# A change to a kernel

A Trainium2 kernel in raw Bass. Each change is traced through the code before it is run; then its result is given, and at the end why.

## The kernel

This version passes the check below. Parts that the changes do not touch are left out, as marked.

~~~python
import concourse.bass as bass
from concourse import mybir
from contextlib import ExitStack, contextmanager
F32 = mybir.dt.float32
F16 = mybir.dt.float16
I32 = mybir.dt.int32
ALU = mybir.AluOpType
ACT = mybir.ActivationFunctionType
AX = mybir.AxisListType
N, D, E_GNN = 625, 768, 20000
P, T = 125, 5
ET = E_GNN // P
KD = D // 128
HALF = D // 2
SLOPE, EPS = 0.2, 1e-5
ABSENT = -1e30
TRASH = N * N
G = 8
LAG_B, LAG_S = 2, 5
X, FF = 16, 1536
TOP = 3
KF = FF // 128
S = 128
SHARED = (N + S - 1) // S
MAXT = SHARED + (N * TOP + X * (S - 1)) // S
MINT = SHARED + (N * TOP + S - 1) // S
# ... lines 27 to 44 left out
def gnn_moe(nc, a, out):
    top = ExitStack()
    with top:
        def sb(name, shape, dt=F32, ctx=top):
            return ctx.enter_context(nc.sbuf_tensor(name, shape, dt))
        def dram(name, shape, dt=F32):
            return nc.dram_tensor(name, shape, dt, kind="Internal").ap()
        bank = [top.enter_context(nc.psum_tensor(f"bank{i}", [128, 512], F32)) for i in range(8)]
        x_rows = sb("x_rows", [P, T, D])
        ident = sb("ident", [128, 128])
        eps = sb("eps", [128, 1])
        before = sb("before", [P, P])
        ones = sb("ones", [P, P])
        slot_out = dram("slot_out", (NTAB * S, D))
        gnn = ExitStack()
        with gnn:
            graph_layers(nc, a, gnn, sb, dram, bank, x_rows, ident, eps, before, ones, slot_out)
        moe = ExitStack()
        with moe:
            mixture(nc, a, out, moe, sb, dram, bank, x_rows, ident, eps, before, ones, slot_out)
def row_stats(nc, chain, src, width, stats, mv):
    parts = width // (384 if width == D else 512)
    step = width // parts
    for c in range(parts):
        last = nc.vector.bn_stats(stats[:, c, :], src[:, c * step:(c + 1) * step])
        if c < parts - 1:
            last.then_inc(chain.sem, 1)
            chain.n += 1
    chain(last)
    chain(nc.vector.bn_aggr(mv, stats[:, 0:parts, :].rearrange("p c s -> p (c s)")))
def graph_layers(nc, a, gnn, sb, dram, bank, x_rows, ident, eps, before, ones, slot_out):
    def gb(name, shape, dt=F32):
        return sb(name, shape, dt, gnn)
    xn = gb("xn", [P, T, D])
    fs = gb("fs", [P, T, D])
    counts = gb("counts", [P, T, N])
    edge_idx = gb("edge_idx", [P, ET, 3], I32)
    end_f = gb("end_f", [P, 2, ET])
    src_iota = gb("src_iota", [P, N], F16)
    weights = gb("weights", [128, 2, KD, D])
    vecs = gb("vecs", [P, 5, D])
    attn_s = gb("attn_s", [P, 2, D])
    mv = gb("mv", [P, T, 2])
    stats = gb("stats", [P, 2, 6])
    std = gb("std", [P, T])
    rstd = gb("rstd", [P, T])
# ... lines 91 to 95 left out
    logit_tab = [dram(f"logit_tab{k}", (N * N + P, heads[k])) for k in range(2)]
    fs_tab = [dram(f"fs_tab{k}", (N, D + heads[k])) for k in range(2)]
    fd_tab = [dram(f"fd_tab{k}", (N, D + heads[k])) for k in range(2)]
    with stage(nc) as (prep, sem):
        absent = sb("absent", [128, N * 8], F32, prep)
# ... lines 101 to 112 left out
        with nc.Block() as block:
            @block.sync
            def _(sp):
                sp.dma_start(x_rows[:], a["x"].rearrange("(t p) d -> p t d", p=P)).then_inc(x_in, 16)
                sp.wait_ge(absent_ok, 1)
                tab0 = logit_tab[0][0:N * N, :].rearrange("(t p s) h -> t p (s h)", t=T, p=P)
                for t in range(T):
                    sp.dma_start(tab0[t], absent[0:P, :]).then_inc(tab_set, 16)
                sp.dma_start(logit_tab[1][0:N * N, :].rearrange("(p s) h -> p (s h)", p=P),
                             absent[0:P, 0:N * T]).then_inc(tab_set, 16)
                row = MINT * S
                blocks = 0
                while row < NTAB * S:
                    per = min(6, (NTAB * S - row) // 128)
                    sp.dma_start(slot_out[row:row + 128 * per, :].rearrange("(p r) d -> p (r d)", p=128),
                                 absent[:, 0:per * D]).then_inc(tab_set, 16)
# ... lines 129 to 132 left out
            def _(pool):
                nc.gpsimd.memset(absent[:], ABSENT).then_inc(absent_ok, 1)
                link = Chain(pool, pool_chain)
                link(nc.gpsimd.memset(ident[:], 0.0))
                link(nc.gpsimd.affine_select(out=ident[:], in_=ident[:], compare_op=ALU.not_equal, fill=1.0,
# ... lines 138 to 146 left out
                nc.gpsimd.iota(src_iota[:], pattern=[[1, N]], base=0, channel_multiplier=0,
                               allow_small_or_imprecise_dtypes=True).then_inc(const_ok, 1)
            @block.scalar
            def _(act):
# ... lines 151 to 154 left out
                nc.scalar.activation(std[:], mv[:, :, 1], ACT.Sqrt, bias=eps[0:P, :]).then_inc(prep_act, 1)
            @block.vector
            def _(dve):
# ... lines 158 to 161 left out
                link(nc.vector.scalar_tensor_tensor(out=key[:], in0=end_f[:, 1, :], scalar=float(N),
                                                    in1=end_f[:, 0, :], op0=ALU.mult, op1=ALU.add))
                dve.wait_ge(x_in, 16)
                for t in range(T):
                    row_stats(nc, link, x_rows[:, t, :], D, stats, mv[:, t, :])
# ... lines 167 to 169 left out
                link(nc.vector.reciprocal(rstd[:], std[:]))
                for t in range(T):
                    link(nc.vector.tensor_scalar(xn[:, t, :], x_rows[:, t, :], mv[:, t, 0:1], rstd[:, t:t + 1],
                                                 ALU.subtract, ALU.mult))
                with dve.Fori(0, ET // 8) as g:
# ... lines 175 to 177 left out
                    for b in range(2):
                        dve.wait_ge(keys_turned, 2 * g + b + 1)
                        for u in range(4):
                            last = nc.vector.scalar_tensor_tensor(
                                out=junk[:, u, :], in0=bank[b][0:P, u * P:(u + 1) * P],
                                scalar=key_col[:, b, u:u + 1], in1=later[:], op0=ALU.is_equal, op1=ALU.mult,
                                accum_out=repeats[:, bass.ds(g * 8 + 4 * b + u, 1)])
                            last.then_inc(keys_read, 1)
                            dve.wait_ge(keys_read, g * 8 + 4 * b + u + 1)
                link(nc.vector.tensor_scalar(repeats[:], repeats[:], 1.0, None, ALU.min))
                link(nc.vector.tensor_scalar(tmp[:], key[:], -1.0, trash[:, 0:1], ALU.mult, ALU.add))
                link(nc.vector.tensor_tensor(tmp[:], tmp[:], repeats[:], ALU.mult))
                link(nc.vector.tensor_tensor(tmp[:], tmp[:], key[:], ALU.add))
                link(nc.vector.tensor_copy(edge_idx[:, :, 2], tmp[:]))
            @block.tensor
            def _(pe):
                pe.wait_ge(const_ok, 1)
                with pe.Fori(0, ET // 8) as g:
                    for b in range(2):
                        pe.wait_ge(cols_ok, 2 * g + b + 1)
                        pe.wait_ge(keys_read, g * 8)
                        for u in range(4):
                            last = nc.tensor.transpose(bank[b][0:P, u * P:(u + 1) * P],
                                                       key_col[:, b, u:u + 1].to_broadcast([P, P]),
                                                       ident[0:P, 0:P])
                        last.then_inc(keys_turned, 1)
    for k in range(2):
        H = heads[k]
        HD = D // H
        Ws, Wd, bs, bd, attn, ln_w, ln_b = inputs(k)
        with stage(nc) as (project, sem):
            xT = sb(f"xT{k}", [128, KD, N], F32, project)
            table_rows = sb(f"table_rows{k}", [P, 4, D + H], F32, project)
            prod = sb(f"prod{k}", [P, D], F32, project)
            w_in = [sem(f"w_in{k}{c}") for c in range(2)]
            vec_in, turned, xT_ok = sem(f"vec_in{k}"), sem(f"turned{k}"), sem(f"xT_ok{k}")
            proj_ok, proj_read = sem(f"proj_ok{k}"), sem(f"proj_read{k}")
            tab_row_ok, tab_out, pchain = sem(f"tab_row_ok{k}"), [sem(f"tab_out{k}{u}") for u in range(4)], sem(f"pchain{k}")
            with nc.Block() as block:
                @block.sync
                def _(sp):
                    for c, w in enumerate((Ws, Wd)):
                        sp.dma_start(weights[:, c], w.rearrange("(k p) n -> p k n", p=128)).then_inc(w_in[c], 16)
                    for n in range(2 * T):
                        t, c = divmod(n, 2)
# ... lines 223 to 228 left out
                def _(act):
                    for c, v in enumerate((bs, bd, attn, ln_w, ln_b)):
                        flat = v if len(v.shape) == 1 else v.rearrange("h d -> (h d)")
                        act.dma_start(vecs[:, c, :], flat.partition_broadcast(P)).then_inc(vec_in, 16)
                    for n in range(2 * T):
                        act.wait_ge(turned, n + 1)
                        t, h = divmod(n, 2)
                        nc.scalar.copy(xT[:, 3 * h:3 * h + 3, t * P:(t + 1) * P],
                                       bank[4 + n % 4][:, 0:3 * P].rearrange("p (k n) -> p k n", k=3)).then_inc(xT_ok, 1)
                @block.tensor
                def _(pe):
                    for n in range(2 * T):
                        t, h = divmod(n, 2)
                        if n >= 4:
                            pe.wait_ge(xT_ok, n - 3)
                        for u in range(3):
                            c = 3 * h + u
                            last = nc.tensor.transpose(bank[4 + n % 4][:, u * P:(u + 1) * P],
                                                       xn[:, t, c * 128:(c + 1) * 128], ident[0:P, 0:P])
                        last.then_inc(turned, 1)
                    for n in range(2 * T):
                        t, c = divmod(n, 2)
# ... lines 251 to 254 left out
                        for h in range(2):
                            for kk in range(KD):
                                last = nc.tensor.matmul(bank[2 * (n % 2) + h][0:P, 0:HALF],
                                                        xT[:, kk, t * P:(t + 1) * P],
                                                        weights[:, c, kk, h * HALF:(h + 1) * HALF],
                                                        start=(kk == 0), stop=(kk == KD - 1))
                        last.then_inc(proj_ok, 1)
                @block.vector
                def _(dve):
                    link = Chain(dve, pchain)
                    dve.wait_ge(vec_in, 16 * 5)
                    link(nc.vector.tensor_scalar(attn_s[:, 0, :], vecs[:, 2, :], SLOPE, None, ALU.mult))
                    link(nc.vector.tensor_scalar(attn_s[:, 1, :], vecs[:, 2, :], 1.0 - SLOPE, None, ALU.mult))
                    for n in range(2 * T):
                        t, c = divmod(n, 2)
# ... lines 270 to 272 left out
                        for h in range(2):
                            last = nc.vector.tensor_tensor(table_rows[:, n % 4, h * HALF:(h + 1) * HALF],
                                                           bank[2 * (n % 2) + h][0:P, 0:HALF],
                                                           vecs[:, c, h * HALF:(h + 1) * HALF], ALU.add)
                            if h == 0:
                                link(last)
                        last.then_inc(proj_read, 1)
                        dve.wait_ge(proj_read, n + 1)
                        row = table_rows[:, n % 4, 0:D]
                        if c == 0:
                            link(nc.vector.tensor_copy(fs[:, t, :], row))
                        link(nc.vector.tensor_tensor(prod[:], row, attn_s[:, 0, :], ALU.mult))
                        nc.vector.tensor_reduce(table_rows[:, n % 4, D:D + H],
                                                prod[:].rearrange("p (h d) -> p h d", h=H),
                                                AX.X, ALU.add).then_inc(tab_row_ok, 1)
                        dve.wait_ge(tab_row_ok, n + 1)
        with stage(nc) as (edges, sem):
            z = sb(f"z{k}", [P, G, D + H], F32, edges)
            logit = sb(f"logit{k}", [P, G, H], F32, edges)
            idx = sb(f"idx{k}", [P, G, 3], I32, edges)
            relu = sb(f"relu{k}", [P, 2, D], F32, edges)
            part = sb(f"part{k}", [P, 2, H], F32, edges)
# ... lines 295 to 298 left out
            if k == 0:
                hot = sb("hot", [P, 2, 2, N], F16, edges)
                hot_ok, counted = sem("hot_ok"), sem("counted")
                REST = N - 512
            with nc.Block() as block:
                @block.gpsimd
                def _(pool):
# ... lines 306 to 317 left out
                    def add_destination(u, g):
                        pool.wait_ge(src_in[u], g * 16 + 16)
                        nc.gpsimd.sem_inc(go, 1)
                        nc.gpsimd.indirect_dma_start(
                            z[:, u, :], None, fd_tab[k],
                            bass.IndirectOffsetOnAxis(ap=idx[:, u, 1:2], axis=0),
                            compute_op=ALU.add).then_inc(sum_in[u], 16)
                    def scatter(u, n):
                        pool.wait_ge(logit_ok, n + 1)
                        pool.wait_ge(scattered, n * 16)
                        nc.gpsimd.sem_inc(go, 1)
                        nc.gpsimd.indirect_dma_start(
                            logit_tab[k], bass.IndirectOffsetOnAxis(ap=idx[:, u, 2:3], axis=0),
                            logit[:, u, :], None).then_inc(scattered, 16)
                    for u in range(G):
                        gather_source(u, u, 0, False)
                        if u >= LAG_B:
                            add_destination(u - LAG_B, 0)
                        if u >= LAG_S:
                            scatter(u - LAG_S, u - LAG_S)
                    with pool.Fori(1, ET // G) as g:
                        for u in range(G):
                            gather_source(u, g * G + u, g, True)
                            if u >= LAG_B:
                                add_destination(u - LAG_B, g)
                            else:
                                add_destination(u - LAG_B + G, g - 1)
                            scatter((u - LAG_S) % G, g * G + u - LAG_S)
                    for u in range(LAG_B):
                        add_destination(G - LAG_B + u, ET // G - 1)
                    for u in range(LAG_S):
                        scatter(G - LAG_S + u, ET - LAG_S + u)
                    pool.wait_ge(scattered, 16 * ET)
                @block.vector
                def _(dve):
                    def reduce_tile(u, n, g, again):
                        b = u % 2
                        if k == 0:
                            if again or u >= 2:
                                dve.wait_ge(counted, n - 1)
                            for c in range(2):
                                nc.vector.tensor_scalar(hot[:, b, c, :], src_iota[:], end_f[:, c, bass.ds(n, 1)],
                                                        None, ALU.is_equal).then_inc(hot_ok, 1)
                        dve.wait_ge(sum_in[u], g * 16 + 16)
                        if again:
                            dve.wait_ge(scattered, (n + 1 - G) * 16)
                        if H == 1:
                            nc.vector.scalar_tensor_tensor(out=relu[:, b, :], in0=z[:, u, 0:D], scalar=0.0,
                                                           in1=attn_s[:, 1, :], op0=ALU.max, op1=ALU.mult,
                                                           accum_out=part[:, b, :]).then_inc(part_ok, 1)
                        else:
                            nc.vector.scalar_tensor_tensor(out=relu[:, b, :], in0=z[:, u, 0:D], scalar=0.0,
                                                           in1=attn_s[:, 1, :], op0=ALU.max,
                                                           op1=ALU.mult).then_inc(relu_ok, 1)
                            dve.wait_ge(relu_ok, n + 1)
                            nc.vector.tensor_reduce(part[:, b, :], relu[:, b, :].rearrange("p (h d) -> p h d", h=H),
                                                    AX.X, ALU.add).then_inc(part_ok, 1)
                        dve.wait_ge(part_ok, n + 1)
                        nc.vector.tensor_tensor(logit[:, u, :], part[:, b, :], z[:, u, D:D + H],
                                                ALU.add).then_inc(logit_ok, 1)
                    for u in range(G):
                        reduce_tile(u, u, 0, False)
                    with dve.Fori(1, ET // G) as g:
                        for u in range(G):
                            reduce_tile(u, g * G + u, g, True)
                    if k == 0:
                        dve.wait_ge(counted, ET)
                        for t in range(T):
                            nc.vector.tensor_copy(counts[:, t, 0:512], bank[t][0:P, :])
                            nc.vector.tensor_copy(counts[:, t, 512:N],
                                                  bank[5 + t // 4][0:P, (t % 4) * REST:(t % 4 + 1) * REST])
                if k == 0:
                    @block.tensor
                    def _(pe):
                        def count_tile(u, n, first, final):
                            pe.wait_ge(hot_ok, 2 * n + 2)
                            for t in range(T):
                                dst_hot = hot[:, u % 2, 1, t * P:(t + 1) * P]
                                nc.tensor.matmul(bank[t][0:P, :], dst_hot, hot[:, u % 2, 0, 0:512],
                                                 start=first, stop=final, skip_group_check=True)
                                last = nc.tensor.matmul(
                                    bank[5 + t // 4][0:P, (t % 4) * REST:(t % 4 + 1) * REST], dst_hot,
                                    hot[:, u % 2, 0, 512:N], start=first and t % 4 == 0, stop=final,
                                    skip_group_check=True)
                            last.then_inc(counted, 1)
                        for u in range(G):
                            count_tile(u, u, u == 0, False)
                        with pe.Fori(1, ET // G) as g:
# ... lines 406 to 425 stand in the diff
                    tab = logit_tab[k][0:N * N, :].rearrange("(t p s) h -> t p (s h)", t=T, p=P)
                    for t in range(T):
                        if t >= 2:
                            sp.wait_ge(exp_ok, (t - 1) * H)
# ... lines 430 to 528 stand in the diff
    gate_w, gate_b, fc1_w, fc1_b, ln_w, ln_b, fc2_w, fc2_b = (
        a["L0_ffn_" + n] for n in ("gate_w", "gate_b", "fc1_w", "fc1_b", "ln_w", "ln_b", "fc2_w", "fc2_b"))
    token_rows = dram("token_rows", (N, D))
    slot_token = dram("slot_token", (NTAB * S, 1), I32)
    topv = mb("topv", [P, TOP, T])
    slot_i = mb("slot_i", [P, TOP * T], I32)
    tile_expert = mb("tile_expert", [1, NTAB], I32)
    last_tile = mb("last_tile", [1, 1], I32)
    with stage(nc) as (route, sem):
        def rb(name, shape, dt=F32):
            return sb(name, shape, dt, route)
        xf = rb("xf", [P, T, D])
        xfT = rb("xfT", [128, KD, N])
        gw = rb("gw", [128, KD, X])
        gbias = rb("gbias", [P, X])
        mv, stats = rb("r_mv", [P, T, 2]), rb("r_stats", [P, 2, 6])
        std, rstd = rb("r_std", [P, T]), rb("r_rstd", [P, T])
        pr = rb("pr", [P, T, X])
        m = rb("m", [P, T])
        eq = rb("eq", [P, T, X])
        chosen = rb("chosen", [P, TOP, T, X])
        sel = rb("sel", [P, T, X])
        pos = rb("pos", [P, T, X])
        total = rb("total", [P, X])
        tiles = rb("tiles", [P, X])
        more = rb("more", [P, X])
        ends = rb("tile_ends", [P, X])
        one_x = rb("one_x", [P, X])
        iota_x = rb("iota_x", [P, X])
        iota_j = rb("iota_j", [1, NTAB])
        at_or_past = rb("at_or_past", [1, NTAB, X])
        expert_f = rb("expert_f", [1, NTAB])
        slot_f = rb("slot_f", [P, TOP, T])
        token_id = rb("token_id", [P, T], I32)
        first_f = rb("first_f", [NTAB, S])
        row_is_shared = rb("row_is_shared", [NTAB, S])
        first_i = rb("first_i", [NTAB, S], I32)
        g_in, r_chain, r_var, r_std, xf_ok, x_out = (sem(s) for s in ("g_in", "r_chain", "r_var", "r_std_ok", "xf_ok", "x_out"))
        r_turned, xfT_ok, score_ok, sel_ok, pos_ok, exp_in, exp_out, r_const, r_pool = (
            sem(s) for s in ("r_turned", "xfT_ok", "score_ok", "sel_ok", "pos_ok", "exp_in", "exp_out", "r_const", "r_pool"))
        first_ok, first_out, slots_ok, slot_out_ok = (sem(s) for s in ("first_ok", "first_out", "slots_ok", "slot_out_ok"))
        with nc.Block() as block:
            @block.sync
            def _(sp):
                sp.dma_start(gw[:], gate_w.rearrange("(k p) e -> p k e", p=128)).then_inc(g_in, 16)
                sp.dma_start(gbias[:], gate_b.partition_broadcast(P)).then_inc(g_in, 16)
                sp.wait_ge(first_ok, 1)
                sp.dma_start(slot_token.rearrange("(j s) o -> j (s o)", s=S), first_i[:]).then_inc(first_out, 16)
                sp.wait_ge(xf_ok, T)
                sp.dma_start(token_rows.rearrange("(t p) d -> p t d", p=P), xf[:]).then_inc(x_out, 16)
                sp.wait_ge(x_out, 16)
            @block.gpsimd
            def _(pool):
                link = Chain(pool, r_pool)
                link(nc.gpsimd.iota(iota_x[:], pattern=[[1, X]], base=0, channel_multiplier=0,
                                    allow_small_or_imprecise_dtypes=True))
                link(nc.gpsimd.iota(iota_j[:], pattern=[[1, NTAB]], base=0, channel_multiplier=0,
                                    allow_small_or_imprecise_dtypes=True))
                link(nc.gpsimd.iota(token_id[:], pattern=[[P, T]], base=0, channel_multiplier=1))
                link(nc.gpsimd.iota(first_f[:], pattern=[[1, S]], base=0, channel_multiplier=S,
                                    allow_small_or_imprecise_dtypes=True))
                link(nc.gpsimd.memset(one_x[:], 1.0))
                nc.gpsimd.memset(row_is_shared[:], 1.0).then_inc(r_const, 1)
                pool.wait_ge(first_out, 16)
                pool.wait_ge(slots_ok, 1)
                for n in range(TOP * T):
                    if n:
                        pool.wait_ge(slot_out_ok, 16 * n)
                    nc.gpsimd.indirect_dma_start(
                        slot_token, bass.IndirectOffsetOnAxis(ap=slot_i[:, n:n + 1], axis=0),
                        token_id[:, n % T:n % T + 1], None).then_inc(slot_out_ok, 16)
                pool.wait_ge(slot_out_ok, 16 * TOP * T)
            @block.scalar
            def _(act):
                act.wait_ge(r_var, 1)
                nc.scalar.activation(std[:], mv[:, :, 1], ACT.Sqrt, bias=eps[0:P, :]).then_inc(r_std, 1)
                for n in range(2 * T):
                    t, h = divmod(n, 2)
                    act.wait_ge(r_turned, n + 1)
                    nc.scalar.copy(xfT[:, 3 * h:3 * h + 3, t * P:(t + 1) * P],
                                   bank[n % 4][:, 0:3 * P].rearrange("p (k n) -> p k n", k=3)).then_inc(xfT_ok, 1)
                act.wait_ge(exp_in, 1)
                nc.scalar.activation(pr[:], pr[:], ACT.Exp).then_inc(exp_out, 1)
            @block.tensor
            def _(pe):
                for n in range(2 * T):
                    t, h = divmod(n, 2)
# ... lines 616 to 618 left out
                    for u in range(3):
                        c = 3 * h + u
                        last = nc.tensor.transpose(bank[n % 4][:, u * P:(u + 1) * P],
                                                   xf[:, t, c * 128:(c + 1) * 128], ident[0:P, 0:P])
                    last.then_inc(r_turned, 1)
                pe.wait_ge(g_in, 32)
                for t in range(T):
                    pe.wait_ge(xfT_ok, 2 * t + 2)
                    for c in range(KD):
                        last = nc.tensor.matmul(bank[4][0:P, t * X:(t + 1) * X], xfT[:, c, t * P:(t + 1) * P],
                                                gw[:, c, :], start=(c == 0), stop=(c == KD - 1))
                last.then_inc(score_ok, 1)
                pe.wait_ge(sel_ok, 1)
                for t in range(T):
                    for c in range(t + 1):
                        last = nc.tensor.matmul(bank[5][0:P, t * X:(t + 1) * X], before[:] if c == t else ones[:],
                                                sel[:, c, :], start=(c == 0), stop=(c == t))
                for c in range(T):
                    last = nc.tensor.matmul(bank[6][0:P, 0:X], ones[:], sel[:, c, :], start=(c == 0), stop=(c == T - 1))
                last.then_inc(pos_ok, 1)
            @block.vector
            def _(dve):
                link = Chain(dve, r_chain)
                for t in range(T):
                    row_stats(nc, link, x_rows[:, t, :], D, stats, mv[:, t, :])
                nc.vector.tensor_copy(stats[:, 0, :], stats[:, 1, :]).then_inc(r_var, 1)
                dve.wait_ge(r_var, 1)
                dve.wait_ge(r_std, 1)
                link(nc.vector.reciprocal(rstd[:], std[:]))
                for t in range(T):
                    nc.vector.tensor_scalar(xf[:, t, :], x_rows[:, t, :], mv[:, t, 0:1], rstd[:, t:t + 1],
                                            ALU.subtract, ALU.mult).then_inc(xf_ok, 1)
                dve.wait_ge(r_const, 1)
                link(nc.vector.tensor_scalar(row_is_shared[:], first_f[:], float(SHARED * S), None, ALU.is_lt))
                link(nc.vector.tensor_scalar(first_f[:], first_f[:], float(N - 1), None, ALU.min))
                link(nc.vector.tensor_tensor(first_f[:], first_f[:], row_is_shared[:], ALU.mult))
# ... lines 655 to 657 left out
                link(nc.vector.tensor_tensor(pr[:], bank[4][0:P, 0:T * X].rearrange("p (t e) -> p t e", t=T),
                                             gbias[:].unsqueeze(1).to_broadcast([P, T, X]), ALU.add))
# ... lines 660 to 664 left out
                link(nc.vector.tensor_reduce(m[:], pr[:], AX.X, ALU.add))
                link(nc.vector.reciprocal(m[:], m[:]))
                link(nc.vector.tensor_tensor(pr[:], pr[:], m[:].unsqueeze(2).to_broadcast([P, T, X]), ALU.mult))
                for c in range(TOP):
# ... lines 669 to 671 left out
                    link(nc.vector.tensor_scalar(eq[:], eq[:], float(X), None, ALU.mult))
                    link(nc.vector.tensor_tensor(eq[:], eq[:], iota_x[:].unsqueeze(1).to_broadcast([P, T, X]), ALU.add))
# ... lines 674 to 676 left out
                    link(nc.vector.scalar_tensor_tensor(out=pr[:], in0=chosen[:, c], scalar=-4.0, in1=pr[:],
                                                        op0=ALU.mult, op1=ALU.add))
                link(nc.vector.tensor_tensor(sel[:], chosen[:, 0], chosen[:, 1], ALU.add))
                nc.vector.tensor_tensor(sel[:], sel[:], chosen[:, 2], ALU.add).then_inc(sel_ok, 1)
                dve.wait_ge(pos_ok, 1)
                link(nc.vector.tensor_copy(total[:], bank[6][0:P, 0:X]))
                link(nc.vector.tensor_scalar(tiles[:], total[:], 0.0, None, ALU.is_gt))
                for c in range(1, SHARED):
                    link(nc.vector.tensor_scalar(more[:], total[:], float(c * S), None, ALU.is_gt))
                    link(nc.vector.tensor_tensor(tiles[:], tiles[:], more[:], ALU.add))
                link(nc.vector.tensor_tensor_scan(ends[:], one_x[:], tiles[:], float(SHARED), ALU.mult, ALU.add))
                link(nc.vector.tensor_tensor(more[:], ends[:], tiles[:], ALU.subtract))
                link(nc.vector.tensor_scalar(more[:], more[:], float(S), None, ALU.mult))
                link(nc.vector.tensor_tensor(pos[:], bank[5][0:P, 0:T * X].rearrange("p (t e) -> p t e", t=T),
                                             more[:].unsqueeze(1).to_broadcast([P, T, X]), ALU.add))
                for c in range(TOP):
                    link(nc.vector.tensor_tensor(eq[:], chosen[:, c], pos[:], ALU.mult))
                    link(nc.vector.tensor_reduce(slot_f[:, c, :], eq[:], AX.X, ALU.add))
# ... lines 695 to 697 left out
                link(nc.vector.tensor_reduce(expert_f[:], at_or_past[:], AX.X, ALU.add))
                link(nc.vector.tensor_scalar(expert_f[:], expert_f[:], float(X - 1), None, ALU.min))
                link(nc.vector.tensor_copy(tile_expert[:], expert_f[:]))
                link(nc.vector.tensor_scalar(last_tile[:], ends[0:1, X - 1:X], -1.0, None, ALU.add))
    with stage(nc) as (ff, sem):
# ... lines 703 to 705 left out
        w2 = fb("w2", [128, KF, D])
        xg = fb("xg", [S, D])
# ... lines 708 to 712 left out
        y = fb("y", [S, D])
        row1 = fb("row1", [1, 3 * FF])
        row2 = fb("row2", [1, D])
        all1 = fb("all1", [S, 3 * FF])
        all2 = fb("all2", [S, D])
        mv, stats = fb("e_mv", [S, 2]), fb("e_stats", [S, 3, 6])
        std, rstd = fb("e_std", [S, 1]), fb("e_rstd", [S, 1])
# ... lines 720 to 728 left out
        with nc.Block() as block:
# ... lines 730 to 808 left out
            def _(pe):
                def turn_tokens(j, again):
                    pe.wait_ge(xg_in, 16 * (j + 1))
                    for c in range(KD):
                        last = nc.tensor.transpose(bank[5 + c // 4][:, (c % 4) * S:(c % 4 + 1) * S],
                                                   xg[:, c * 128:(c + 1) * 128], ident[:])
                    last.then_inc(x_turned, 1)
                def first_product(j, slices, again):
                    for c in slices:
# ... lines 818 to 822 left out
                        for b in range(3):
                            last = nc.tensor.matmul(bank[b][:], xgT[:, c, :], w1[:, c, b * 512:(b + 1) * 512],
                                                    start=(c == 0), stop=(c == KD - 1))
                        last.then_inc(w1_used, 1)
                def turn_hidden(j):
                    pe.wait_ge(hn_ok, j + 1)
                    pe.wait_ge(xgT_ok, 2 * (j + 2))
                    for b in range(3):
                        for u in range(4):
                            c = 4 * b + u
                            last = nc.tensor.transpose(bank[5 + b][:, u * S:(u + 1) * S],
                                                       hn[:, c * 128:(c + 1) * 128], ident[:])
                        last.then_inc(h_turned, 1)
                def second_product(j, slices, again):
                    for c in slices:
# ... lines 838 to 843 left out
                        for b in range(2):
                            last = nc.tensor.matmul(bank[3 + b][:, 0:HALF], hT[:, c, :],
                                                    w2[:, c, b * HALF:(b + 1) * HALF],
                                                    start=(c == 0), stop=(c == KF - 1))
                        if c % 2:
                            last.then_inc(w2_used, 1)
# ... lines 850 to 867 left out
            def _(act):
                def copy_tokens(j):
                    act.wait_ge(x_turned, j + 1)
                    act.wait_ge(w1_used, j * KD)
                    nc.scalar.copy(xgT[:, 0:4, :].rearrange("p k s -> p (k s)"), bank[5][:]).then_inc(xgT_ok, 1)
                    nc.scalar.copy(xgT[:, 4:6, :].rearrange("p k s -> p (k s)"), bank[6][:, 0:2 * S]).then_inc(xgT_ok, 1)
                def hidden(j):
# ... lines 875 to 879 left out
                    nc.scalar.activation(std[:], mv[:, 1:2], ACT.Sqrt, bias=eps[:]).then_inc(std_ok, 1)
                def copy_hidden(j, again):
                    for b in range(3):
# ... lines 883 to 885 left out
                        nc.scalar.copy(hT[:, 4 * b:4 * b + 4, :].rearrange("p k s -> p (k s)"),
                                       bank[5 + b][:]).then_inc(hT_ok, 1)
# ... lines 888 to 907 left out
            def _(dve):
                def hidden(j, again):
# ... lines 910 to 913 left out
                    for b in range(3):
                        nc.vector.tensor_tensor(h[:, b * 512:(b + 1) * 512], bank[b][:],
                                                all1[:, b * 512:(b + 1) * 512], ALU.add).then_inc(biased, 1)
                    for b in range(3):
                        dve.wait_ge(gelu_ok, 3 * j + b + 1)
                        nc.vector.bn_stats(stats[:, b, :], h[:, b * 512:(b + 1) * 512]).then_inc(stat_ok, 1)
# ... lines 920 to 923 left out
                    nc.vector.bn_aggr(mv[:], stats[:].rearrange("p c s -> p (c s)")).then_inc(aggr_ok, 1)
                    dve.wait_ge(aggr_ok, j + 1)
                    nc.vector.scalar_tensor_tensor(out=h[:], in0=h[:], scalar=mv[:, 0:1], in1=all1[:, FF:2 * FF],
                                                   op0=ALU.subtract, op1=ALU.mult).then_inc(centred, 1)
                    dve.wait_ge(std_ok, j + 1)
                    nc.vector.reciprocal(rstd[:], std[:]).then_inc(rstd_ok, 1)
# ... lines 930 to 933 left out
                    nc.vector.scalar_tensor_tensor(out=hn[:], in0=h[:], scalar=rstd[:, 0:1], in1=all1[:, 2 * FF:3 * FF],
                                                   op0=ALU.mult, op1=ALU.add).then_inc(hn_ok, 1)
                def output(j, again):
# ... lines 937 to 940 left out
                    for b in range(2):
                        nc.vector.tensor_tensor(y[:, b * HALF:(b + 1) * HALF], bank[3 + b][:, 0:HALF],
                                                all2[:, b * HALF:(b + 1) * HALF], ALU.add).then_inc(y_sb, 1)
# ... lines 944 to 951 left out
    with stage(nc) as (last_stage, sem):
        gathered = sb("gathered", [P, TOP * T, D], F32, last_stage)
        shared = sb("shared", [P, T, D], F32, last_stage)
        slots_in = [sem(f"slots_in{t}") for t in range(T)]
        shared_in, f_chain, row_done, written = sem("shared_in"), sem("f_chain"), sem("row_done"), sem("written")
        with nc.Block() as block:
            @block.sync
            def _(sp):
                sp.dma_start(shared[:], slot_out[0:N, :].rearrange("(t p) d -> p t d", p=P)).then_inc(shared_in, 16)
                for t in range(T):
                    sp.wait_ge(row_done, t + 1)
                    sp.dma_start(out[t * P:(t + 1) * P, :], x_rows[:, t, :]).then_inc(written, 16)
# ... lines 964 to 973 left out
            def _(dve):
                link = Chain(dve, f_chain)
                dve.wait_ge(shared_in, 16)
                for t in range(T):
                    link(nc.vector.tensor_tensor(x_rows[:, t, :], x_rows[:, t, :], shared[:, t, :], ALU.add))
                    dve.wait_ge(slots_in[t], 16 * TOP)
                    for c in range(TOP):
                        last = nc.vector.scalar_tensor_tensor(out=x_rows[:, t, :], in0=gathered[:, c * T + t, :],
                                                              scalar=topv[:, c, t:t + 1], in1=x_rows[:, t, :],
                                                              op0=ALU.mult, op1=ALU.add)
                        if c < TOP - 1:
                            link(last)
                    last.then_inc(row_done, 1)
def kernel(**inputs):
# ... lines 988 to 997 left out
    out = nc.dram_tensor("out_0", (N, D), F32, kind="ExternalOutput").ap()
# ... lines 999 to 1001 left out
~~~

## The check

Each version is built for the chip and then run in the instruction-level simulator with its race detector on. The run must end, and the outputs must be finite and agree with the reference within bounds. A version can fail by a data race, a semaphore race, a deadlock, NaN or inf, wrong values, a read of memory that it has not written, or a refusal by the build. The simulator fills memory that was never written with NaN and refuses most reads of bytes that still belong to an earlier tile. The race detector takes semaphore waits and drains, with what follows from them, as order. Queue order serves between TensorE's matmuls and transposes, except in the row-tile case below; on another engine it does not order a compute instruction's write after an earlier compute instruction's read, whatever the distance. It also counts as data races, when nothing orders them, two engines on one PSUM bank and 32-partition quadrant, reads included; two matmuls from different row tiles of one tiling mode into one bank and quadrant; and two Pool instructions in which different Q7 cores both read or both write the same 16 partitions, the cores being counted from each operand's start partition. A wait on an engine's compute instruction covers its earlier compute instructions. Most reads of SBUF or PSUM bytes last written under another tensor's name are refused, padding included.

## Change 1, to the kernel above

~~~diff
--- before.py
+++ after.py
@@ -406,20 +406,21 @@
                             for u in range(G):
                                 count_tile(u, g * G + u, False, False)
         with stage(nc) as (attend, sem):
+            LEAD, RING = 2, 4
+            HEADS = T * H
             pair = sb(f"pair{k}", [P, 2, N, H], F32, attend)
-            prob = sb(f"prob{k}", [P, H, N], F32, attend)
+            prob = sb(f"prob{k}", [P, RING, N], F32, attend)
             probT = sb(f"probT{k}", [P, 2, T, P], F32, attend)
-            negmax = sb(f"negmax{k}", [P, H], F32, attend)
-            den = sb(f"den{k}", [P, H], F32, attend)
+            negmax = sb(f"negmax{k}", [P, 2, H], F32, attend)
+            den = sb(f"den{k}", [P, 2, H], F32, attend)
             rden = sb(f"rden{k}", [P, H], F32, attend)
             o = sb(f"o{k}", [P, D], F32, attend)
             o_neg = sb(f"o_neg{k}", [P, D], F32, attend)
-            res = sb(f"res{k}", [P, T, D], F32, attend) if k == 1 else None
+            res = sb(f"res{k}", [P, T, D], F32, attend) if k == 1 else xn
             pair_in = [sem(f"pair_in{k}{u}") for u in range(2)]
             max_ok, exp_ok, prob_ok, turned, probT_ok, summed, achain, neg_ok, elu_ok, std_ok, mul_ok, var_ok = (
                 sem(f"{s}{k}") for s in ("max_ok", "exp_ok", "prob_ok", "p_turned", "probT_ok", "summed", "achain",
                                          "neg_ok", "elu_ok", "std_ok", "mul_ok", "a_var_ok"))
-            cols = [(h * HD, HD) for h in range(H)] if H > 1 else [(0, HALF), (HALF, HALF)]
             with nc.Block() as block:
                 @block.sync
                 def _(sp):
@@ -430,99 +431,121 @@
                         sp.dma_start(pair[:, t % 2].rearrange("p s h -> p (s h)"), tab[t]).then_inc(pair_in[t % 2], 16)
                 @block.tensor
                 def _(pe):
-                    for t in range(T):
-                        for h in range(H):
-                            n = t * H + h
-                            b = 2 + 2 * (n % 2)
-                            pe.wait_ge(prob_ok, n + 1)
-                            if n >= 2:
-                                pe.wait_ge(probT_ok, 2 * (n - 1))
+                    def turn(n):
+                        b = 4 + 2 * (n % 2)
+                        pe.wait_ge(prob_ok, n + 1)
+                        if n >= 2:
+                            pe.wait_ge(probT_ok, 2 * (n - 1))
+                        for c in range(T):
+                            to = bank[b][0:P, c * P:(c + 1) * P] if c < 4 else bank[b + 1][0:P, 0:P]
+                            last = nc.tensor.transpose(to, prob[:, n % RING, c * P:(c + 1) * P], ident[0:P, 0:P])
+                        last.then_inc(turned, 1)
+                    def weighted_sum(n):
+                        t, h = divmod(n, H)
+                        pe.wait_ge(probT_ok, 2 * (n + 1))
+                        if t >= 2 and h == 0:
+                            pe.wait_ge(mul_ok, 2 * (t - 1))
+                        for lo, w in ([(h * HD, HD)] if H > 1 else [(0, HALF), (HALF, HALF)]):
                             for c in range(T):
-                                to = bank[b][0:P, c * P:(c + 1) * P] if c < 4 else bank[b + 1][0:P, 0:P]
-                                last = nc.tensor.transpose(to, prob[:, h, c * P:(c + 1) * P], ident[0:P, 0:P])
-                            last.then_inc(turned, 1)
-                            pe.wait_ge(probT_ok, 2 * (n + 1))
-                            if t >= 1 and h == 0:
-                                pe.wait_ge(mul_ok, 2 * t)
-                            for lo, w in ([cols[h]] if H > 1 else cols):
-                                for c in range(T):
-                                    last = nc.tensor.matmul(bank[lo // HALF][0:P, lo % HALF:lo % HALF + w],
-                                                            probT[:, n % 2, c, :], fs[:, c, lo:lo + w],
-                                                            start=(c == 0), stop=(c == T - 1))
-                            last.then_inc(summed, 1)
+                                last = nc.tensor.matmul(
+                                    bank[2 * (t % 2) + lo // HALF][0:P, lo % HALF:lo % HALF + w],
+                                    probT[:, n % 2, c, :], fs[:, c, lo:lo + w], start=(c == 0), stop=(c == T - 1))
+                        last.then_inc(summed, 1)
+                    turn(0)
+                    for n in range(HEADS):
+                        if n + 1 < HEADS:
+                            turn(n + 1)
+                        weighted_sum(n)
                 @block.scalar
                 def _(act):
-                    for t in range(T):
-                        for h in range(H):
-                            n = t * H + h
-                            if h == 0:
-                                act.wait_ge(max_ok, t + 1)
-                            if t >= 1:
-                                act.wait_ge(turned, n - H + 1)
-                            nc.scalar.activation(prob[:, h, :], pair[:, t % 2, :, h], ACT.Exp,
-                                                 bias=negmax[:, h:h + 1]).then_inc(exp_ok, 1)
-                        for h in range(H):
-                            n = t * H + h
-                            act.wait_ge(turned, n + 1)
-                            if n >= 2:
-                                act.wait_ge(summed, n - 1)
-                            b = 2 + 2 * (n % 2)
-                            nc.scalar.copy(probT[:, n % 2, 0:4, :].rearrange("p c q -> p (c q)"),
-                                           bank[b][0:P, 0:4 * P]).then_inc(probT_ok, 1)
-                            nc.scalar.copy(probT[:, n % 2, 4, :], bank[b + 1][0:P, 0:P]).then_inc(probT_ok, 1)
+                    def exps(n):
+                        t, h = divmod(n, H)
+                        act.wait_ge(max_ok, t + 1)
+                        if n >= RING:
+                            act.wait_ge(turned, n - RING + 1)
+                        nc.scalar.activation(prob[:, n % RING, :], pair[:, t % 2, :, h], ACT.Exp,
+                                             bias=negmax[:, t % 2, h:h + 1]).then_inc(exp_ok, 1)
+                    def copy_turned(n):
+                        act.wait_ge(turned, n + 1)
+                        if n >= 2:
+                            act.wait_ge(summed, n - 1)
+                        b = 4 + 2 * (n % 2)
+                        nc.scalar.copy(probT[:, n % 2, 0:4, :].rearrange("p c q -> p (c q)"),
+                                       bank[b][0:P, 0:4 * P]).then_inc(probT_ok, 1)
+                        nc.scalar.copy(probT[:, n % 2, 4, :], bank[b + 1][0:P, 0:P]).then_inc(probT_ok, 1)
+                    def elu(t):
                         act.wait_ge(neg_ok, t + 1)
                         nc.scalar.activation(o_neg[:], o_neg[:], ACT.Exp).then_inc(elu_ok, 1)
+                    for n in range(LEAD):
+                        exps(n)
+                    for n in range(HEADS):
+                        if n + LEAD < HEADS:
+                            exps(n + LEAD)
+                        copy_turned(n)
+                        if n >= H and n % H == min(1, H - 1):
+                            elu(n // H - 1)
+                    elu(T - 1)
                     act.wait_ge(var_ok, 1)
                     nc.scalar.activation(std[:], mv[:, :, 1], ACT.Sqrt, bias=eps[0:P, :]).then_inc(std_ok, 1)
                 @block.vector
                 def _(dve):
                     link = Chain(dve, achain)
-                    for t in range(T):
+                    def maxima(t):
                         dve.wait_ge(pair_in[t % 2], 16 * (t // 2 + 1))
-                        if t >= 1:
-                            dve.wait_ge(exp_ok, t * H)
-                        nc.vector.tensor_reduce(negmax[:], pair[:, t % 2].rearrange("p s h -> p h s"),
+                        if t >= 2:
+                            dve.wait_ge(exp_ok, (t - 1) * H)
+                        nc.vector.tensor_reduce(negmax[:, t % 2, :], pair[:, t % 2].rearrange("p s h -> p h s"),
                                                 AX.X, ALU.max, negate=True).then_inc(max_ok, 1)
-                        for h in range(H):
-                            n = t * H + h
-                            dve.wait_ge(exp_ok, n + 1)
-                            nc.vector.tensor_tensor_reduce(prob[:, h, :], prob[:, h, :], counts[:, t, :], 1.0, 0.0,
-                                                           ALU.mult, ALU.add, den[:, h:h + 1]).then_inc(prob_ok, 1)
+                    def weigh(n):
+                        t, h = divmod(n, H)
+                        dve.wait_ge(exp_ok, n + 1)
+                        nc.vector.tensor_tensor_reduce(prob[:, n % RING, :], prob[:, n % RING, :], counts[:, t, :],
+                                                       1.0, 0.0, ALU.mult, ALU.add,
+                                                       den[:, t % 2, h:h + 1]).then_inc(prob_ok, 1)
+                    def finish(t):
                         dve.wait_ge(prob_ok, (t + 1) * H)
-                        link(nc.vector.tensor_scalar(den[:], den[:], 1e-30, None, ALU.max))
-                        link(nc.vector.reciprocal(rden[:], den[:]))
+                        link(nc.vector.tensor_scalar(rden[:], den[:, t % 2, :], 1e-30, None, ALU.max))
+                        link(nc.vector.reciprocal(rden[:], rden[:]))
                         dve.wait_ge(summed, (t + 1) * H)
                         for c in range(2):
                             hh = max(H // 2, 1)
                             scale = rden[:, (c * hh) % H:(c * hh) % H + hh]
                             nc.vector.tensor_tensor(
                                 o[:, c * HALF:(c + 1) * HALF].rearrange("p (h d) -> p h d", h=hh),
-                                bank[c][0:P, 0:HALF].rearrange("p (h d) -> p h d", h=hh),
+                                bank[2 * (t % 2) + c][0:P, 0:HALF].rearrange("p (h d) -> p h d", h=hh),
                                 scale.unsqueeze(2).to_broadcast([P, hh, HALF // hh]), ALU.mult).then_inc(mul_ok, 1)
                         dve.wait_ge(mul_ok, 2 * t + 2)
                         nc.vector.tensor_scalar(o_neg[:], o[:], 0.0, None, ALU.min).then_inc(neg_ok, 1)
                         dve.wait_ge(elu_ok, t + 1)
                         link(nc.vector.scalar_tensor_tensor(out=o[:], in0=o[:], scalar=0.0, in1=o_neg[:],
                                                             op0=ALU.max, op1=ALU.add))
-                        dest = xn[:, t, :] if k == 0 else res[:, t, :]
                         if k == 0:
-                            link(nc.vector.scalar_tensor_tensor(out=dest, in0=o[:], scalar=-1.0, in1=dest,
-                                                                op0=ALU.add, op1=ALU.add))
+                            link(nc.vector.scalar_tensor_tensor(out=res[:, t, :], in0=o[:], scalar=-1.0,
+                                                                in1=res[:, t, :], op0=ALU.add, op1=ALU.add))
                         else:
-                            link(nc.vector.tensor_scalar(dest, o[:], -1.0, None, ALU.add))
-                        row_stats(nc, link, dest, D, stats, mv[:, t, :])
+                            link(nc.vector.tensor_scalar(res[:, t, :], o[:], -1.0, None, ALU.add))
+                        row_stats(nc, link, res[:, t, :], D, stats, mv[:, t, :])
+                    maxima(0)
+                    for n in range(HEADS):
+                        t, h = divmod(n, H)
+                        if h == H // 2 and t + 1 < T:
+                            maxima(t + 1)
+                        weigh(n)
+                        if n >= H and h == min(1, H - 1):
+                            finish(t - 1)
+                    finish(T - 1)
                     nc.vector.tensor_copy(stats[:, 0, :], stats[:, 1, :]).then_inc(var_ok, 1)
                     dve.wait_ge(var_ok, 1)
                     dve.wait_ge(std_ok, 1)
                     link(nc.vector.reciprocal(rstd[:], std[:]))
                     for t in range(T):
-                        dest = xn[:, t, :] if k == 0 else res[:, t, :]
-                        link(nc.vector.scalar_tensor_tensor(out=dest, in0=dest, scalar=mv[:, t, 0:1],
+                        link(nc.vector.scalar_tensor_tensor(out=res[:, t, :], in0=res[:, t, :], scalar=mv[:, t, 0:1],
                                                             in1=vecs[:, 3, :], op0=ALU.subtract, op1=ALU.mult))
-                        link(nc.vector.scalar_tensor_tensor(out=dest, in0=dest, scalar=rstd[:, t:t + 1],
-                                                            in1=vecs[:, 4, :], op0=ALU.mult, op1=ALU.add))
+                        link(nc.vector.scalar_tensor_tensor(out=res[:, t, :], in0=res[:, t, :],
+                                                            scalar=rstd[:, t:t + 1], in1=vecs[:, 4, :],
+                                                            op0=ALU.mult, op1=ALU.add))
                         if k == 1:
-                            link(nc.vector.tensor_tensor(x_rows[:, t, :], x_rows[:, t, :], dest, ALU.add))
+                            link(nc.vector.tensor_tensor(x_rows[:, t, :], x_rows[:, t, :], res[:, t, :], ALU.add))
 def mixture(nc, a, out, moe, sb, dram, bank, x_rows, ident, eps, before, ones, slot_out):
     def mb(name, shape, dt=F32):
         return sb(name, shape, dt, moe)
~~~

### Trace

1. Hunks in order.
   - Constants: `LEAD, RING = 2, 4`, `HEADS = T * H`.
   - Buffers: `prob` becomes `[P, RING, N]`, `negmax` and `den` become `[P, 2, H]`, and `res` aliases `xn` when k == 0. `cols` is dropped.
   - TensorE: `turn(n)` uses banks 4 to 7. `weighted_sum(n)` uses banks `2 * (t % 2) + lo // HALF`, so 0 to 3. `turn(n + 1)` is issued before `weighted_sum(n)`.
   - ScalarE: `exps`, `copy_turned` and `elu`, with exps two heads ahead and `elu` delayed.
   - VectorE: `maxima`, `weigh` and `finish`, with `maxima(t + 1)` at `h == H // 2` and `finish(t - 1)` at `h == min(1, H - 1)`.
   - Tail: `dest` is replaced by `res[:, t, :]`.

2. Head counts. `tab0` has rows `(s h)` with s = 625 and is filled from `absent`, whose width is N * 8, so H = 8 for k = 0. `logit_tab[1]`, viewed as `(p s) h -> p (s h)`, has 5000 / 8 * 5 = 3125 values per partition times H. It is filled from `absent[0:P, 0:N * T]`, which is 3125 wide. So H = 1 for k = 1, and HEADS is 40 and then 5.

3. Space and shapes. For k = 0, `prob` shrinks from 8 * 2500 = 20000 to 10000 bytes per partition. For k = 1 it grows from 2500 to 10000, but there `pair` is 5000 bytes against 40000 for k = 0. Even with `res` at 15360 bytes, the k = 1 stage is smaller than the k = 0 one. `[P, 2, H]` slices such as `negmax[:, t % 2, h:h + 1]` are ordinary [P, 1] operands.

4. Can `prob` be overwritten too soon? `exps(n)` writes slot n % 4 and for n >= 4 waits `turned >= n - 3`, which is `turn(n - 4)`. For n = 4 that is `turned >= 1`. That turn itself waited `prob_ok >= n - 3`, so `weigh(n - 4)` is also finished. The slot is free.

5. PSUM.
   - Turning: `turn(2)` writes banks 4 and 5 and waits `probT_ok >= 2`, both copies of head 0. `turn(39)` waits 76, both copies of head 37. This is ordered.
   - Sums: at t = 2, h = 0, banks 0 and 1 are reused after `mul_ok >= 2`, both multiplications of `finish(0)`. While `finish(t - 1)` reads one pair of banks, TensorE writes sums in the other pair and transposes in 4 to 7. No bank is shared.
   - `start=(c == 0)` clears the bits of the whole bank on the quadrants written, as the Trainium skill's PSUM page says. Each head's group is completed before the next one starts, though, so finished columns keep their data.

6. `probT[:, n % 2]` is overwritten after `summed >= n - 1`, which is `weighted_sum(n - 2)`. The sum waits `probT_ok >= 2 * (n + 1)`. Both directions are covered.

7. `negmax`, `den`, `rden`. `maxima(t)` for t >= 2 waits `exp_ok >= (t - 1) * H`, so every exponential of tile t - 2 has read its half. The read of `den` half t % 2 in `finish(t - 2)` goes through `link`, before any `weigh` of tile t. `rden` is rewritten after `mul_ok >= 2t + 2` of the previous finish. No unordered write is found. The SP refill of `pair` waits `exp_ok >= (t - 1) * H`, with the matching maximum completed earlier through `max_ok`.

8. Does the k = 0 order progress?
   - VectorE issues `maxima(1)` before `weigh(4)`. ScalarE needs it for `exps(8)` at trip 6, so it is there in time.
   - `finish(0)` follows `weigh(9)` and needs `summed >= 8`. `weighted_sum(7)` follows `turn(8)` on TensorE, whose `prob_ok >= 9` is met.
   - ScalarE trip 9 issues `exps(11)` (`max_ok >= 2`, `turned >= 8`) and `copy_turned(9)` (`turned >= 10`, `summed >= 8`), then `elu(0)`. `exps(11)` and `copy_turned(9)` need nothing from VectorE past `weigh(9)`, and `elu(0)` needs only `neg_ok >= 1`, which `finish(0)` raises before it waits for `elu_ok`.
   - Middle trip: `exps(24)` at ScalarE trip 22 needs `max_ok >= 4`, from `maxima(3)` at VectorE n = 20. `finish(1)` at n = 17 is before that, and its `elu(1)` is at ScalarE trip 17, before trip 22.
   - Last: after n = 39, `finish(4)` and `elu(4)` meet at the ends of both queues.
   
   Layer 0 closes.

9. Does the same order progress with H = 1? Here `H // 2` = 0 and `min(1, H - 1)` = 0, so both conditions hold on every trip. The VectorE sequence is:
   - before the loop: `maxima(0)`, `max_ok` = 1;
   - n = 0: `maxima(1)`, `max_ok` = 2, then `weigh(0)`;
   - n = 1: `maxima(2)`, `max_ok` = 3 (needs `exp_ok >= 1` and the refill of `pair`, both available after `exps(0)`), then `weigh(1)`, then `finish(0)`;
   - n = 2: `maxima(3)`, which would make `max_ok` = 4.
   
   Inside `finish(0)` stands `dve.wait_ge(elu_ok, t + 1)`, so `elu_ok >= 1` is needed before n = 2.

10. The ScalarE sequence with H = 1 is:
    - `exps(0)` and `exps(1)`, with `max_ok` 1 and 2;
    - trip 0: `exps(2)` with `max_ok >= 3`, met by `maxima(2)`; then `copy_turned(0)`. The condition `n >= H` is false, so no `elu`;
    - trip 1: `exps(3)`, as 1 + 2 < 5. Its first line is `act.wait_ge(max_ok, t + 1)` with t = 3, so `max_ok >= 4`. Only after it come `copy_turned(1)` and `elu(0)`.
    
    `elu(0)` is the only increment that can bring `elu_ok` to 1.

11. Closing the cycle. ScalarE waits at `exps(3)` for the fourth maximum. VectorE issues that maximum only after leaving `finish(0)`. `finish(0)` waits for `elu(0)`, which is behind `exps(3)` on ScalarE. Could another engine raise `max_ok`? Its only increment is in `maxima`. Could `finish(0)` stop earlier for another reason and later resume? `weighted_sum(0)` needs `turn(1)`, hence `weigh(1)`, and `copy_turned(0)`. All are issued, so `summed >= 1` is met and `neg_ok` reaches 1. VectorE then reaches the `elu_ok` wait and stays there. Timing plays no part.

12. Remaining places. `res = xn` for k = 0 matches the old `dest`. The tail's normalisation chain is unchanged in order. TensorE during the stall holds at `turn(2)`, since `weigh(2)` never comes, and SP needs `exp_ok >= 3` to load tile 4, for which `exps(2)` suffices. These follow the stall or are harmless.

13. Weighing. No race, space or operand fault was found ahead of it, and layer 0 runs through. In layer 1 the ScalarE lead of two heads is two whole tiles, while VectorE offers maxima only one tile ahead and finishes the previous tile in between. The mutual wait between `max_ok >= 4` and `elu_ok >= 1` is met on every schedule. The forecast is a deadlock in the attend stage of k = 1.

Verdict before the run: it deadlocks (chance of passing: 3 in 100).

### Result

The version deadlocked.

~~~text
DeadlockException: Deadlock detected!
simulate(): machine quiescent with 14 timeline(s) still parked — deadlock:
  Core 0: DVE waits for ACT, ACT waits for DVE.
  The program has branches, so an instruction said to be still to come may never run.
  Core 0: DVE is stuck at I-3821 (TensorScalarPtr, kernel.py:520): elu_ok1 (Sem110) is 0 and must be >= 1. ACT I-3771 (Activation, kernel.py:478) would add 1, but comes 3 instructions after I-3766, where ACT is stuck; 4 more instructions would add to
~~~

## Trying a fix

Step 11 found this fault: DVE at I-3821 sees `elu_ok1` at 0, needing 1, while ACT is stuck at I-3766, before I-3771. The text is cut before ACT's semaphore. The lead must not exceed the one tile that `maxima` runs ahead; capping `LEAD` at `H` leaves layer 0 alone.

~~~diff
--- before.py
+++ after.py
@@ -407,5 +407,5 @@
                                 count_tile(u, g * G + u, False, False)
         with stage(nc) as (attend, sem):
-            LEAD, RING = 2, 4
+            LEAD, RING = min(2, H), 4
             HEADS = T * H
             pair = sb(f"pair{k}", [P, 2, N, H], F32, attend)
~~~

With H = 1, ScalarE trip 1 issues `exps(2)`, whose `max_ok >= 3` is met before `finish(0)`, then `copy_turned(1)` and `elu(0)`. Later trips likewise need only the maximum issued before the `finish` that awaits their `elu`. TensorE's `turn(n + 1)` needs `weigh(n + 1)`, which precedes `finish(n)`. No buffer or count changes. What remains is a race in layer 1 or later that the stall hid; the waits on the half buffers appear to cover them. Chance of passing: 91 in 100.

The patched version passed the check.

The run confirms the cure: with a lead of one, layer 1 ends, no race that the stall could have hidden shows, and the outputs agree in the simulator; the patched version was not run on a chip. It gives up one head of exponential lead in layer 1 and keeps the rings, the split banks and the delayed `elu`. Layer 0 still gets `LEAD` = 2. The try's bound of one tile is necessary but not enough for every `H`. With H = 8, `maxima(t + 1)` is issued at head 4 of tile t, after `finish(t - 1)` at head 1, so a lead of 7 or 8 heads would close the same cycle. The patch is safe there because `min(2, H)` stays at 2. No other printed place needs the same mend.

## Why change 1 failed

The deciding rule comes from the code: two waits never end when the increment that each needs sits behind the other on the other engine. A chip would hang too, since each engine's stream stops at its own wait.

Before the change there was no lead: ScalarE's loop gave a tile's `elu_ok` increment before it waited for the next tile's maximum, so no wait for a later tile's maximum stood ahead of what VectorE needed.

The trace in hindsight. The forecast was right. Steps 9 to 11 decided it, and step 8's check of H = 8 held as well. Recounted: `turn(39)` waits `probT_ok >= 76`; `exps(24)` falls in trip 22, after `finish(1)` at n = 17. The suffix of `elu_ok1` puts the stall in layer 1, and its value 0 puts it at the first finished tile; the 4 further increments match `elu(1)` to `elu(4)`. ACT is stuck 3 instructions before the increment, which fits `exps(3)` followed by the two copies of `copy_turned(1)` and then `elu(0)`. H = 8 and H = 1 were inferred from the printed fill shapes because the `heads` line is left out; the stall fits them. The pass of the patched version agrees with steps 4 to 8 in the simulator only.

To carry over. When a software pipeline's lead is counted in heads but its partner engine advances per tile, run both engines' issue orders by hand for each head count, the smallest included. A prefetch wait may stand ahead of an increment that the partner needs, as `exps(2)` does in the patched version, but only if what it waits for does not itself come after the partner's wait for that increment.
